# A change to a kernel

A Trainium2 kernel in raw Bass. Each change is traced through the code before it is run; then its result is given, and at the end why.

## The inputs

From the reference program:

~~~python
kernel_name = 'mk_decoder_preln_d1_seqx_r2_1687d3'
~~~

The reference program's inputs, by name, type and shape:

~~~text
x: float32 [16, 100, 512]
ctx_768: float32 [16, 722, 384]
L0_attn_Wq: float32 [512, 512]
L0_attn_bq: float32 [512]
L0_attn_Wk: float32 [512, 512]
L0_attn_bk: float32 [512]
L0_attn_Wv: float32 [512, 512]
L0_attn_bv: float32 [512]
L0_attn_Wo: float32 [512, 512]
L0_attn_bo: float32 [512]
L0_xattn_q_w: float32 [512, 512]
L0_xattn_q_b: float32 [512]
L0_xattn_kv_w: float32 [384, 1024]
L0_xattn_kv_b: float32 [1024]
L0_xattn_proj_w: float32 [512, 512]
L0_xattn_proj_b: float32 [512]
L0_ffn_gate_w: float32 [8, 512]
L0_ffn_gate_b: float32 [8]
L0_ffn_expert_w: float32 [8, 512, 512]
L0_ffn_expert_b: float32 [8, 512]
~~~

## The kernel

This version passes the check below. Parts that the changes do not touch are left out, as marked.

~~~python
from contextlib import ExitStack
import concourse.bass as bass
import numpy as np
from concourse import mybir
F32 = mybir.dt.float32
F16 = mybir.dt.float16
ALU = mybir.AluOpType
ACT = mybir.ActivationFunctionType
AXIS = mybir.AxisListType
P = 128
B, L, D = 16, 100, 512
LC, DC = 722, 384
H, DH = 16, 32
E = 8
T = B * L
KD, KC = D // P, DC // P
HT = P // DH
CT = 6
CW = 128
CLAST = LC - (CT - 1) * CW
LCP = CT * CW
HC = LC // 2
HP = LCP // 2
HV = 2 * DH + 1
VP = HV + 1
PT = 3 * HT * L
GROUPS = H // HT
MSCALE = 2.0 ** -15
WSCALE = 32.0
# ... lines 30 to 33 left out
BANK = 512
KLOW, KHIGH, QLOW, QHIGH = range(4)
PHASES = 5
STEPS = [
# ... lines 38 to 51 left out
    ["T2a", "exp2a", "SO", "CK4"],
    ["T2b", "exp2b", "CK5", "high2a", "low2a", "max_A3", "CK6"],
    ["A3", "OP", "high2b"],
    ["B3", "stats_mid", "max_B3", "CV4", "norm_mid", "CV5", "bias_mid"],
    ["MX3", "X2T", "low2b", "PV1"],
    ["T3a", "exp3a", "stats_x", "CQ", "norm_x", "high3a"],
    ["T3b", "exp3b", "CK7", "split_cq", "PV2", "high3b"],
]
TAIL = ("low3a", "low3b", "PV3", "scale_heads", "TT", "TP")
# ... lines 61 to 67 stand in the diff
EARLY_ROWS = B * L - 2 * L
LATE = 2
TILES = EARLY + LATE
SLOT_TILES = (2 * EARLY_ROWS + E * (P - 1)) // P
SLOTS = SLOT_TILES * P
# ... lines 73 to 76 left out
def turn(t):
    return (sum(tile_rows(t)) - 1) // L + 2
def moved(steps, name, to):
    return [[c for c in step if c != name] + ([name] if h == to else []) for h, step in enumerate(steps)]
# ... lines 81 to 109 stand in the diff
    ([f"ST{j + 2}"] if j + 2 < SLOT_TILES else []) + [f"SM{j}"] + END_EXTRA.get(j + 1, []) for j in range(SLOT_TILES)]
def steps_of(n):
    if n == B - 1:
        return LAST_STEPS
    if n == B:
        return END_STEPS
    every = [list(step) for step in (moved(STEPS, "TP", 7) if n == B - 2 else STEPS)]
    for t in range(EARLY - 1):
        if turn(t) == n:
            for h, name in ((2, "FS"), (3, "FN"), (5, "FX"), (7, "FL")):
                every[h].append(f"{name}{t}")
    extra = GATE_EXTRA if n == B - 2 else {2: ["FG0"], 7: ["BV0", "BV1"]} if n < 0 else {}
    for h, names in extra.items():
        every[h] += names
    return every
# ... lines 125 to 131 stand in the diff
        self.cross, self.prep, self.tail = 0 <= n < B, n < B - 1, n >= 1
        self.steps = [[c for c in step if c[:2] in FFN_KINDS or self._has(c)] for step in steps_of(n)]
        self.order = [c for step in self.steps for c in step if is_chunk(c)]
        self.first = before.first + len(before.order) if before else 0
        self.first_split = before.first_split + sum(c in SPLIT for c in before.order) if before else 0
    def _has(self, name):
        return self.tail if name in TAIL else self.cross if name in CROSS else self.prep
    def bank(self, chunk):
        return (self.done(chunk) - 1) % 4
    def bank_free(self, chunk):
        return self.done(chunk) - 4 if self.done(chunk) > 4 else None
    def done(self, chunk):
        return self.first + self.order.index(chunk) + 1
# ... lines 145 to 153 left out
def build_layer(nc, x, ctx, sWq, sbq, sWk, sbk, sWv, sbv, sWo, sbo, cWq, cbq, cWkv, cbkv, cWp, cbp,
                gW, gb, eW, eb, rope, x2_dram, out):
    with ExitStack() as stack:
        def sb(name, shape, dt=F32):
            return stack.enter_context(nc.sbuf_tensor(name, shape, dt))
        def sem(name):
            return stack.enter_context(nc.semaphore(name))
        bank = sb("bank", [P, 4 * KD * 2 * D + KC * 4 * D + KD * 2 * D + 2 * 2 * KD * LCP + 2 * (4 * PT + P - L)], F16)
# ... lines 162 to 171 left out
        wT_all = bank[:, 0:E * KD * 2 * D].rearrange("p (e k s f) -> p e k s f", e=E, k=KD, s=2)
# ... lines 173 to 221 left out
        psum = stack.enter_context(nc.psum_tensor("psum", [P, 8, BANK], F32))
        score = psum[:, 0:HT]
        filler = [psum[:, b] for b in (6, 7, 4, 5)]
# ... lines 225 to 231 left out
        chunk_ready, chunk_high, chunk_out = sem("chunk_ready"), sem("chunk_high"), sem("chunk_out")
# ... lines 233 to 247 left out
        def split3(pe, out_ap, pairs):
            last = None
            for i, (a, b) in enumerate(pairs):
                for j, (pa, pb) in enumerate(((0, 0), (0, 1), (1, 0))):
                    last = pe.matmul(out_ap, a(pa), b(pb), start=(i == 0 and j == 0),
                                     stop=(i == len(pairs) - 1 and j == 2))
            return last
# ... lines 255 to 262 left out
        xT3 = [early_T if t < EARLY else late_T[t - EARLY] for t in range(TILES)]
# ... lines 264 to 277 left out
        part = ring32["first"], ring32["second"]
        row_sum = ([y_kept[:, i] for i in range(4)] + [cv_all[1].bitcast(F32)[:, i * D:(i + 1) * D] for i in range(6)] +
                   [prob16[1].bitcast(F32)[:, 0:D]])
        STACK = 72
# ... lines 282 to 286 left out
        e_bias_raw = x_norm[1][0:STACK]
# ... lines 288 to 293 left out
        g_raw, g_T, g_bias = sv_space.bitcast(F32)[0:E], sb("g_T", [P, 2, KD, E], F16), sb("g_bias", [P, E])
        gates, picked, first, tie, g_scaled = (
            route_all[:, i * TILES * E:(i + 1) * TILES * E].rearrange("p (t e) -> p t e", e=E) for i in range(5))
        rank = sb("rank", [P, E])
        best = sb("best", [P, TILES])
# ... lines 299 to 305 left out
        slot_f = sb("slot_f", [P, 2, EARLY])
# ... lines 307 to 309 left out
        expert_i = sb("expert_i", [1, SLOT_TILES], mybir.dt.int32)
        after_probs = prob[:].rearrange("p i n -> p (i n)")
        gT_tok = after_probs[0:STACK, 0:TILES * P // 2].bitcast(F16).rearrange("e (t p) -> e t p", t=TILES)
        g_loaded, e_bias_loaded, gates_zeroed = sem("g_loaded"), sem("e_bias_loaded"), sem("gates_zeroed")
        y_loaded = [sem(f"y_loaded{t}") for t in range(TILES)]
        y_stored = sem("y_stored")
        again_loaded = [sem(f"again_loaded{i}") for i in range(4)]
        e_loaded = [sem(f"e_loaded{e}") for e in range(E)]
# ... lines 318 to 325 stand in the diff
        place_consts, picks_ready, first_ready, placed = (
            sem(n) for n in ("place_consts", "picks_ready", "first_ready", "placed"))
        place_step, experts_ready = sem("place_step"), sem("experts_ready")
        ring_zeroed, slots_zeroed = sem("ring_zeroed"), sem("slots_zeroed")
# ... lines 330 to 332 left out
        slot_ready, slot_out = sem("slot_ready"), sem("slot_out")
# ... lines 334 to 337 left out
        y_ready, g_part_set = sem("y_ready"), sem("g_part_set")
        its = {it.n: it for it in iterations()}
# ... lines 340 to 346 left out
        def load_y(sp, t):
# ... lines 348 to 351 left out
            if 2 <= t < EARLY:
                sp.wait_ge(y_stored, 16 * (t - 1))
                sp.wait_ge(chunk_out, its[turn(t - 2)].done(f"FX{t - 2}"))
# ... lines 355 to 357 left out
            sp.wait_ge(f_norm, t + 1)
            sp.dma_start(xn_dram[at:at + n], y_norm[t][0:n]).then_inc(y_stored, 16)
        def load_again(sp, t):
            at, n = tile_rows(t)
# ... lines 362 to 367 stand in the diff
            sp.wait_ge(sum_done, t + 1)
            sp.dma_start(out.rearrange("b l d -> (b l) d")[at:at + n], row_sum[t][0:n])\
              .then_inc(sum_stored[t % 4], 16)
        def load_sum(sp, t):
            sp.dma_start(row_sum[t][0:tile_rows(t)[1]], x2_rows(t)).then_inc(sum_loaded[t], 16)
        def store_late(sp, t):
            at, n = tile_rows(t)
            sp.dma_start(out.rearrange("b l d -> (b l) d")[at:at + n], y[t]).then_inc(late_stored, 16)
        def load_slots(sp, j):
            sp.dma_start(slots[:, j % 4], xs_dram[j * P:(j + 1) * P]).then_inc(slots_loaded[j % 4], 16)
        def store_slots(sp, j):
            sp.wait_ge(slot_out, j + 1)
            sp.dma_start(ys_dram[j * P:(j + 1) * P], slots_out[:, j % 4]).then_inc(slots_stored[j % 4], 16)
        def all_scattered(engine):
            for i in range(4):
                engine.wait_ge(scattered[i], 32 * ((EARLY - i + 3) // 4))
# ... lines 384 to 407 stand in the diff
            else:
                pe.wait_ge(slot_out, j - 3)
            if j == 0:
                pe.wait_ge(experts_ready, 1)
            pe.wait_ge(chunk_out, its[B].done(f"ST{j}"))
            e = pe.value_load(expert_i[0:1, j:j + 1], min_val=0, max_val=E - 1)
            split3(pe, psum[:, j % 4, 0:D], [(lambda p, k=k: slotsT[j % 3][:, p, k],
                                              lambda p, k=k: wT_all[:, bass.ds(e, 1), k, p].rearrange("p e f -> p (e f)"))
                                             for k in range(KD)]).then_inc(slot_ready, 1)
        def act_slots(act, j):
            act.wait_ge(slot_ready, j + 1)
            if j >= 4:
# ... lines 420 to 457 stand in the diff
                dve.wait_ge(g_exp, part + 1)
                step(dve.tensor_reduce(most, g, AXIS.X, ALU.add))
                step(dve.reciprocal(most, most))
                step(dve.tensor_tensor(g, g, over(best), ALU.mult))
            elif stage == 2:
                dve.wait_ge(rank_set, E)
                take_most(g)
                step(dve.tensor_tensor(pick, high, over(best), ALU.is_equal))
                step(dve.scalar_tensor_tensor(low, pick, -4.0, g, ALU.mult, ALU.add))
            else:
                take_most(low)
# ... lines 469 to 475 stand in the diff
            dve.memset(e_bias_raw, 0.0).then_inc(stack_zeroed, 1)
        def dve_stack(dve, part):
            tiles = routed_tiles(part)
# ... lines 479 to 486 stand in the diff
                dve.tensor_copy(gates_stack[:, tiles, DH * i:DH * i + E], gates_high[:, tiles]).then_inc(stacked, 1)
            dve.tensor_tensor(gates_stack[:, tiles, 2 * DH:2 * DH + E], gates[:, tiles], gates_high[:, tiles],
                              ALU.subtract).then_inc(stacked, 1)
        def dve_bias_split(dve):
            dve.wait_ge(e_bias_loaded, 48)
            dve.tensor_copy(e_bias, e_bias_raw).then_inc(eb_high, 1)
            dve.wait_ge(eb_high, 1)
            low = slice(DH, DH + E)
            dve.tensor_tensor(e_bias[low], e_bias_raw[low], e_bias[low], ALU.subtract).then_inc(eb_split, 1)
        def dve_picks(dve):
            tiles = routed_tiles(0)
            dve.tensor_tensor(first_of[:], picked[:, tiles], first[:, tiles], ALU.subtract).then_inc(first_ready, 1)
            dve.wait_ge(place_consts, PLACE_CONSTS)
            rows = tile_rows(EARLY - 1)[1]
            dve.tensor_copy(picked16[:, 0:EARLY - 1], picked[:, 0:EARLY - 1]).then_inc(picks_ready, 1)
            dve.tensor_copy(picked16[0:rows, EARLY - 1], picked[0:rows, EARLY - 1]).then_inc(picks_ready, 1)
        def dve_place(dve, ranks):
            done = [0] if ranks is not None else [10]
            def step(op):
                op.then_inc(place_step, 1)
                done[0] += 1
                dve.wait_ge(place_step, done[0])
# ... lines 509 to 524 left out
            dve.tensor_copy(slot_i[:], slot_f[:]).then_inc(placed, 1)
            assert done[0] == 10
        def place_experts(dve, step):
# ... lines 528 to 531 left out
            for i, pick in enumerate((first_of[:], first[:, routed_tiles(0)])):
                step(dve.tensor_tensor(g_pick[:, i], pick, g_scaled[:, routed_tiles(0)], ALU.mult))
                dve.tensor_reduce(g_part[:, i], g_pick[:, i], AXIS.X, ALU.add).then_inc(g_part_set, 1)
        def ffn_vector(dve):
            def add_parts(t):
                dve.wait_ge(parts_loaded[t], 32)
                s = row_sum[t]
                dve.scalar_tensor_tensor(s, part[0][:, t % 4], g_part[:, 0, t:t + 1], s, ALU.mult, ALU.add)\
                   .then_inc(sum_step, 1)
                dve.wait_ge(sum_step, t + 1)
                dve.scalar_tensor_tensor(s, part[1][:, t % 4], g_part[:, 1, t:t + 1], s, ALU.mult, ALU.add)\
# ... lines 543 to 559 stand in the diff
                pool.wait_ge(placed, 1)
            pool.wait_ge(again_loaded[t % 4], 16 * (t // 4 + 1))
            for i in range(2):
                pool.indirect_dma_start(xs_dram[:, :], bass.IndirectOffsetOnAxis(ap=slot_i[0:n, i, t:t + 1], axis=0),
                                        y_again[t][0:n], None).then_inc(scattered[t % 4], 16)
        def ffn_pool(pool):
            for i in range(4):
                pool.wait_ge(slots_stored[i], 16 * ((SLOT_TILES - i + 3) // 4))
# ... lines 568 to 576 left out
        def ffn_norm(pool, t):
            n = y[t].shape[0]
            if t == EARLY:
                pool.wait_ge(chunk_out, its[B - 1].all_before())
            pool.wait_ge(f_stats, t + 1)
            pool.tensor_scalar(nmean3[0:n, t:t + 1], moments3[0:n, t, 0:1], -1.0, None, ALU.mult).then_inc(f_half, 1)
            pool.tensor_scalar(rstd3[0:n, t:t + 1], moments3[0:n, t, 1:2], EPS, None, ALU.add).then_inc(f_half, 1)
# ... lines 584 to 599 left out
        def sync_iteration(sp, it):
            n = it.n
            if n == 1:
                sp.wait_ge(ring_zeroed, 1)
                sp.dma_start(xs_dram.rearrange("(j p) d -> p j d", p=P),
                             y_kept[:, 0].unsqueeze(1).to_broadcast([P, SLOT_TILES, D])).then_inc(slots_zeroed, 16)
# ... lines 606 to 618 left out
            if it.tail:
                sp.wait_ge(chunk_out, it.done("TP"))
# ... lines 621 to 628 left out
            if n == B - 2:
# ... lines 630 to 632 left out
                sp.wait_ge(chunk_out, it.done(f"FL{EARLY - 1}"))
# ... lines 634 to 639 left out
        def last_loads(sp, it):
            sp.wait_ge(chunk_out, it.all_before())
            sp.wait_ge(exp_done, 2 * GROUPS * (B - 1))
            for e in range(3, E - 1):
# ... lines 644 to 653 stand in the diff
            for j in range(4):
                load_slots(sp, j)
            for j in range(SLOT_TILES):
                if j + 4 < SLOT_TILES:
                    sp.wait_ge(chunk_out, it.done(f"ST{j}"))
                    load_slots(sp, j + 4)
                if j >= 2:
                    store_slots(sp, j - 2)
                if 4 <= j < 4 + EARLY:
                    if j == 4:
                        sp.wait_ge(chunk_out, it.done("PV3"))
# ... lines 665 to 672 stand in the diff
            load_x(sp, 0)
            sp.dma_start(raw[:, 0], sWq.rearrange("(k p) f -> p k f", p=P)).then_inc(raw_loaded[0], 16)
            sp.dma_start(rope_t[:], rope).then_inc(const_loaded, 16)
            for i, b in enumerate((sbq, sbk, cbq, cbkv[0:D], sbv, cbkv[D:2 * D])):
# ... lines 677 to 679 left out
            sp.dma_start(g_bias[:], gb.partition_broadcast(P)).then_inc(const_loaded, 16)
# ... lines 681 to 691 left out
        def pe_chunk(pe, it, name):
# ... lines 693 to 697 left out
            last = None
            kind, i = name[:2], int(name[2:]) if name[2:].isdigit() else 0
            if name in ("X1T", "X2T"):
                pe.wait_ge(norm_done, 2 * m + (1 if name == "X1T" else 2))
                for k in range(KD):
                    last = pe.transpose(f[:, k * L:(k + 1) * L], x_norm[name == "X2T"][0:L, k * P:(k + 1) * P],
                                        ident[0:L, 0:L])
            elif kind == "BV":
# ... lines 706 to 708 left out
                last = split3(pe, f[0:L, 0:D],
                              [(lambda p, k=k: b_value[:, i, p, k:k + 1].to_broadcast([P, L]),
                                lambda p, k=k: w[:, k, p]) for k in range(KD)])
            elif name in ("SQ", "SK", "CQ"):
# ... lines 713 to 716 left out
                for o in range(KD):
                    last = split3(pe, f[:, o * L:(o + 1) * L],
                                  [(lambda p, k=k: w[:, k, p, o * P:(o + 1) * P], lambda p, k=k: xT[:, p, k])
                                   for k in range(KD)])
            elif name == "SV":
                last = split3(pe, f[0:L, 0:D], [(lambda p, k=k: xT[:, p, k], lambda p, k=k: w_self["v"][:, k, p])
                                                for k in range(KD)])
            elif kind == "SS":
# ... lines 725 to 730 left out
                for o in range(KD):
                    for c, (a, b) in enumerate(((QHIGH, KHIGH), (QHIGH, KLOW), (QLOW, KHIGH))):
                        for g, bank in ((i, f), (i + 1, filler[it.bank(other)])):
                            rows = slice(DH * g, DH * (g + 1))
                            last = pe.matmul(bank[0:L, o * L:(o + 1) * L], split_qk[rows, a, o], split_qk[rows, b, o],
                                             start=c == 0, stop=c == 2)
                            if o == KD - 1 and c == 2:
                                last.then_inc(chunk_ready, 1)
                return
            elif kind == "SP":
                pe.wait_ge(s_scaled, 4 * m + i + 1)
                for j in range(4):
                    last = pe.transpose(f[0:L, j * L:(j + 1) * L], s_sc[:, i, j * L:(j + 1) * L], ident[0:L, 0:L])
            elif name == "SO":
                pe.wait_ge(chunk_out, it.done("SP3"))
                for o in range(KD):
                    for j, (pv, pp) in enumerate(((0, 0), (0, 1), (1, 0))):
                        for c in range(HT):
                            last = pe.matmul(f[DH * c:DH * (c + 1), o * L:(o + 1) * L], sv[:, HT * o + c, pv],
                                             s_scT[:, c, (pp * KD + o) * L:(pp * KD + o + 1) * L],
                                             start=j == 0, stop=j == 2)
            elif kind == "MX":
                pe.wait_ge(max_joined, GROUPS * it.n + i + 1)
                last = pe.transpose(f[:, 0:L], c_max[:], ident[0:L, 0:L])
            elif kind == "PV":
                n, odd = (it.n - 1, not it.odd) if i == GROUPS - 1 else (it.n, it.odd)
                pe.wait_ge(prob_low, 2 * (GROUPS * n + i) + 2)
                for c in range(HT):
                    for t in range(CT):
                        r = CLAST if t == CT - 1 else CW
                        for p in range(2):
                            at = ((p * 2 + t // 3) * HT + c) * 3 * L + t % 3 * L
                            last = pe.matmul(f[:, c * HV:(c + 1) * HV], prob16[i % 2][0:r, at:at + P],
                                             cv[odd][0:r, t, HT * i + c, 0:HV],
                                             start=t + p == 0, stop=t + p == CT)
            elif name == "TT":
                pe.wait_ge(c_out_done, it.n)
                for k in range(KD):
                    last = pe.transpose(f[:, k * L:(k + 1) * L], c_out[:, k * P:(k + 1) * P], ident[0:L, 0:L])
            elif name in ("OP", "TP"):
                pe.wait_ge(chunk_out, it.done("SO" if name == "OP" else "TT"))
                w = w_self["o"] if name == "OP" else w_cross["p"]
                rows = oT if name == "OP" else tT
                last = split3(pe, f[0:L, 0:D], [(lambda p, k=k: rows[:, p, k], lambda p, k=k: w[:, k, p])
                                                for k in range(KD)])
            elif kind == "CX":
                pe.wait_ge(ctx_loaded, 16 * 2 * (m + 1))
                k, hf = i // 2, i % 2
                for j in range(3):
                    r = CLAST if 3 * hf + j == CT - 1 else CW
                    last = pe.transpose(f[:, j * CW:j * CW + r], c_raw[0:r, 3 * hf + j, k * P:(k + 1) * P],
                                        ident[0:r, 0:r])
            elif kind == "CK":
# ... lines 784 to 787 left out
                last = split3(pe, f[:, 0:HC],
                              [(lambda p, k=k: w_kv[:, k, p, o * P:(o + 1) * P],
                                lambda p, k=k: cT[:, k, p, hf * HC:(hf + 1) * HC]) for k in range(KC)])
            elif kind == "FG":
                pe.wait_ge(g_loaded, 16)
                for k in range(KD):
                    last = pe.transpose(f[:, k * E:(k + 1) * E], g_raw[:, k * P:(k + 1) * P], ident[0:E, 0:E])
            elif kind == "FW":
                e, k = int(name[2]), int(name[3])
                pe.wait_ge(e_loaded[e], 16)
                for o in range(KD):
                    last = pe.transpose(f[:, o * P:(o + 1) * P], raw_e[e][:, o, k * P:(k + 1) * P], ident[:])
            elif kind == "FX":
                pe.wait_ge(f_norm, i + 1)
                n = y[i].shape[0]
                for k in range(KD):
                    last = pe.transpose(f[:, k * n:(k + 1) * n], y_norm[i][:, k * P:(k + 1) * P], ident[0:n, 0:n])
            elif kind == "ST":
                pe.wait_ge(slots_loaded[i % 4], 16 * (i // 4 + 1))
                for k in range(KD):
# ... lines 808 to 824 stand in the diff
                          start=True, stop=False)
                for t in range(EARLY):
                    last = pe.matmul(f[:, (t + 1) * E:(EARLY + 1) * E].rearrange("p (t e) -> p t e", e=E), ones16[:],
                                     picked16[:, t].unsqueeze(1).to_broadcast([P, EARLY - t, E]),
                                     start=False, stop=t == EARLY - 1)
            elif kind == "FL":
                pe.wait_ge(chunk_out, it.done(f"FX{i}"))
                last = split3(pe, f[0:y[i].shape[0], 0:E],
                              [(lambda p, k=k: xT3[i][:, p, k], lambda p, k=k: g_T[:, p, k]) for k in range(KD)])
            elif kind == "CV":
# ... lines 835 to 838 left out
                last = split3(pe, f[0:r, 0:D],
                              [(lambda p, k=k: cT[:, k, p, i * CW:i * CW + r],
                                lambda p, k=k: w_kv[:, k, p, D:2 * D]) for k in range(KC)])
            last.then_inc(chunk_ready, 1)
        def pe_scores(pe, it, o, hf):
# ... lines 844 to 848 left out
            if hf == 0:
                pe.wait_ge(chunk_out, its[it.n - 1].done(f"CK{2 * o + 1}"))
# ... lines 851 to 856 left out
            for i, (a, b) in enumerate(((0, 0), (0, 1), (1, 0))):
                for c in range(HT):
                    rows = slice(DH * c, DH * (c + 1))
                    last = pe.matmul(score[0:L, c, 0:HC], cq[it.odd][rows, a, o],
                                     split_k[it.odd][rows, b, o, hf * HC:(hf + 1) * HC], start=i == 0, stop=i == 2)
            last.then_inc(score_ready, 1)
        def pe_turned_scores(pe, it, o, part):
            if part == 0:
                pe.wait_ge(chunk_out, it.done(f"MX{o}"))
            else:
                pe.wait_ge(exp_done, 2 * (GROUPS * it.n + o) + 1)
            for j in range(3):
                t = 3 * part + j
                for i, (a, b) in enumerate(((0, 0), (0, 1), (1, 0), (None, None))):
                    for c in range(HT):
                        rows = slice(DH * c, DH * (c + 1))
                        last = pe.matmul(score[:, c, j * L:(j + 1) * L],
# ... lines 874 to 876 left out
            last.then_inc(turned_ready, 1)
# ... lines 878 to 889 left out
        def _(pe):
            pe.wait_ge(ident_done, 2)
            pe.wait_ge(const_loaded, 16 * 10)
            pe.transpose(psum[:, 7, 0:6 * KD], b_rows[:], ident[0:6 * KD, 0:6 * KD]).then_inc(bias_ready_T, 1)
            raw = flat32[:, 0:5 * KD * D].rearrange("p (w k f) -> p w k f", w=5, k=KD)
            for i in range(4 * KD):
# ... lines 896 to 901 left out
                for o in range(KD):
                    last = pe.transpose(psum[:, i % 8, o * P:(o + 1) * P], raw[:, w, o, k * P:(k + 1) * P], ident[:])
                last.then_inc(wT_ready, 1)
# ... lines 905 to 955 left out
        def act_probs_high(act, it, o, part):
            g = GROUPS * it.n + o
            if part == 0 and g >= 2:
                act.wait_ge(chunk_ready, (it if o >= 1 else its[it.n - 1]).done(f"PV{(o - 2) % GROUPS}"))
# ... lines 960 to 962 left out
        def act_iteration(act, it):
            n = it.n
            for h, step in enumerate(it.steps):
                if n < 0 and 1 <= h < 4:
                    w, src, loaded = cross_weights[h - 1]
                    act.wait_ge(loaded, 16)
                    act.activation(w[:, :, 0], src, ACT.Copy, scale=WSCALE).then_inc(w_high, 1)
# ... lines 970 to 994 left out
        def dve_cross_weights(dve, i):
            w, src, _ = cross_weights[i]
            dve.wait_ge(w_high, i + 1)
            dve.scalar_tensor_tensor(w[:, :, 1], src, WSCALE, w[:, :, 0], ALU.mult, ALU.subtract).then_inc(w_low, 1)
        def dve_chunk(dve, it, name):
# ... lines 1000 to 1007 left out
            def low(dst, src, high):
# ... lines 1009 to 1035 left out
            elif name == "OP":
                dve.wait_ge(x_biased, 2 * m + 1)
                if it.tail:
                    dve.wait_ge(chunk_out, it.done("TP"))
# ... lines 1040 to 1065 left out
            elif kind == "FW":
                w = wT_all[:, int(name[2]), int(name[3])]
                op = dve.scalar_tensor_tensor(w[:, 1], f[:, 0:D], WSCALE, w[:, 0], ALU.mult, ALU.subtract)
            elif kind == "FX":
                op = low(xT3[i][:, 1].rearrange("p k t -> p (k t)"), f[:, 0:KD * y[i].shape[0]],
                         xT3[i][:, 0].rearrange("p k t -> p (k t)"))
            elif kind == "ST":
                op = low(slotsT[i % 3][:, 1].rearrange("p k t -> p (k t)"), f[:, 0:KD * P],
                         slotsT[i % 3][:, 0].rearrange("p k t -> p (k t)"))
            elif kind == "FL":
# ... lines 1076 to 1091 stand in the diff
                op = dve.tensor_copy(gT_tok[:, tiles.start:tiles.stop].rearrange("e t p -> e (t p)"),
                                     f[0:STACK, 0:len(tiles) * P])
            elif kind == "BS":
                if i < EARLY:
# ... lines 1096 to 1111 stand in the diff
                op = dve.tensor_copy(best[:, 0:1], slot_f[:, 0, 0:1])
            elif kind == "CV":
                r = CLAST if i == CT - 1 else CW
                op = low(cv_half[odd_m][0:r, i, :, 1], f[0:r, 0:D].rearrange("k (h d) -> k h d", h=H),
                         cv_half[odd_m][0:r, i, :, 0])
            elif kind == "PV":
                heads = f[0:L, 0:HT * HV].rearrange("q (c w) -> q c w", c=HT)
                dve.tensor_reduce(c_out[:, HT * DH * i:HT * DH * (i + 1)].rearrange("q (c d) -> q c d", c=HT),
# ... lines 1120 to 1131 left out
        def dve_stats(dve, src, count):
            if not (count < 1):
                dve.wait_ge(ln_shift, 2 * count)
            dve.bn_stats(stats[0:L], src).then_inc(bn_done, 1)
            dve.wait_ge(bn_done, count + 1)
            dve.bn_aggr(moments[0:L], stats[0:L]).then_inc(stats_done, 1)
        def ffn_stats(dve, t):
# ... lines 1139 to 1141 left out
            else:
                dve.wait_ge(chunk_out, its[B + t - EARLY - 1].done("TP"))
# ... lines 1144 to 1148 left out
        def dve_iteration(dve, it):
            n, m = it.n, it.n + 1
            for h, step in enumerate(it.steps):
                if n < 0 and 1 <= h < 4:
# ... lines 1153 to 1156 left out
                    if h == 3:
                        dve.wait_ge(w_low, 3)
                        for i in range(2):
                            dve.memset(cv[i][:, :, :, 2 * DH:HV], 1.0).then_inc(v_padded, 1)
# ... lines 1161 to 1190 left out
        def dve_self_sums(dve, m, i):
            dve.wait_ge(s_exp, 2 * m + i + 1)
            dve.tensor_reduce(s_sum[:, 8 * i:8 * i + 8],
                              s_sc[:, 2 * i:2 * i + 2].rearrange("q g (j k) -> q (g j) k", j=4),
                              AXIS.X, ALU.add).then_inc(s_sum_done, 1)
# ... lines 1196 to 1205 left out
        def _(dve):
# ... lines 1207 to 1215 left out
            dve.memset(gates, 0.0).then_inc(gates_zeroed, 1)
            for e in range(E):
                dve.memset(rank[:, e:e + 1], float(E - e)).then_inc(rank_set, 1)
# ... lines 1219 to 1227 left out
            for i in range(4 * KD):
                dve.wait_ge(wT_high, i + 1)
                w = w_self["qkvo"[i // KD]]
                dve.scalar_tensor_tensor(w[:, i % KD, 1], psum[:, i % 8], WSCALE, w[:, i % KD, 0],
                                         ALU.mult, ALU.subtract).then_inc(wT_low, 1)
            pipeline(dve, dve_iteration)
            ffn_vector(dve)
        def pool_norm(pool, dst, src, count):
            pool.wait_ge(stats_done, count + 1)
            pool.tensor_scalar(shift[0:L, 0:1], moments[0:L, 0:1], -1.0, None, ALU.mult).then_inc(ln_shift, 1)
            pool.tensor_scalar(shift[0:L, 1:2], moments[0:L, 1:2], EPS, None, ALU.add).then_inc(ln_shift, 1)
            pool.wait_ge(ln_shift, 2 * count + 2)
            pool.tensor_tensor(rstd[0:L], shift[0:L, 1:2], half[0:L], ALU.pow).then_inc(ln_rstd, 1)
            pool.wait_ge(ln_rstd, count + 1)
            pool.tensor_scalar(dst[0:L], src, shift[0:L, 0:1], rstd[0:L, 0:1], ALU.add, ALU.mult)\
                .then_inc(norm_done, 1)
        def pool_bias(pool, src, count, x_bias):
            pool.wait_ge(norm_done, count + 1)
            pool.tensor_tensor(src, src, x_bias[:], ALU.add).then_inc(x_biased, 1)
        def pool_split_q(pool, odd, count):
            pool.tensor_copy(cq[odd][:, 0], tmp_q[:]).then_inc(cq_high, 1)
            pool.wait_ge(cq_high, count + 1)
            pool.tensor_tensor(cq[odd][:, 1], tmp_q[:], cq[odd][:, 0], ALU.subtract).then_inc(cq_split, 1)
        def pool_rotate(pool, it, which, part):
            name = ("SQ", "SK")[which]
            count = 2 * (it.n + 1) + which
            tmp, high, low = ((tmp_q, QHIGH, QLOW), (tmp_k, KHIGH, KLOW))[which]
            rotation = rope_t[:].unsqueeze(1).to_broadcast([P, KD, L])
            if part == 0:
                pool.wait_ge(chunk_out, it.done(name))
                pool.tensor_tensor(split_qk[:, high], tmp[:], rotation, ALU.mult).then_inc(qk_high, 1)
            elif part == 1:
                pool.wait_ge(qk_high, count + 1)
                pool.tensor_tensor(tmp[:], tmp[:], rotation, ALU.mult).then_inc(qk_rotated, 1)
            else:
                pool.wait_ge(qk_rotated, count + 1)
                pool.tensor_tensor(split_qk[:, low], tmp[:], split_qk[:, high], ALU.subtract).then_inc(qk_split, 1)
# ... lines 1265 to 1269 left out
        def pool_self_scale(pool, m, g):
            pool.wait_ge(s_rinv_done, 2 * m + g // 2 + 1)
            probs = s_sc[:, g].rearrange("q (j k) -> q j k", j=4)
            pool.tensor_tensor(probs, probs, s_rinv[:, 4 * g:4 * g + 4].unsqueeze(2).to_broadcast([L, 4, L]),
                               ALU.mult).then_inc(s_scaled, 1)
        def pool_heads_scale(pool, it):
            pool.wait_ge(chunk_out, it.done("PV3"))
# ... lines 1277 to 1380 left out
~~~

## The check

Each version is built for the chip and then run in the instruction-level simulator with its race detector on. The run must end, and the outputs must be finite and agree with the reference within bounds. A version can fail by a data race, a semaphore race, a deadlock, NaN or inf, wrong values, a read of memory that it has not written, or a refusal by the build. The simulator fills memory that was never written with NaN and refuses most reads of bytes that still belong to an earlier tile.

## Change 1, to the kernel above

~~~diff
--- before.py
+++ after.py
@@ -61,7 +61,7 @@
 CROSS = tuple(f"{w}{g}" for w in ("A", "B", "max_A", "max_B", "MX") for g in range(GROUPS)) + ("PV0", "PV1", "PV2") + tuple(
     f"{w}{g}{p}" for w in ("T", "exp", "high", "low") for g in range(GROUPS) for p in "ab" if w != "low" or g < GROUPS - 1)
 CHUNKS = ("X1T", "X2T", "SQ", "SK", "CQ", "SV", "SO", "OP", "TT", "TP")
-CHUNK_KINDS = ("CX", "CK", "CV", "SS", "SP", "MX", "PV", "BV", "FX", "FG", "FW", "FL", "FR", "ST", "GT", "BS", "DD")
+CHUNK_KINDS = ("CX", "CK", "CV", "SS", "SP", "MX", "PV", "BV", "FX", "FG", "FW", "FL", "FR", "ST", "GT", "BS")
 def is_chunk(name):
     return name in CHUNKS or name[:2] in CHUNK_KINDS
 EARLY = 11
@@ -81,29 +81,30 @@
 GATE_EXTRA = {10: ["FS10"], 11: ["FN10"], 12: ["FX10"], 13: ["FL10"], 14: ["RT00", "RE0"], 15: ["RT01"], 16: ["RT02"],
               17: ["RT03", "RP"], 18: ["FR"], 19: ["SC0"]}
 LAST_STEPS = [
-    ["low3a", "A0", "max_A0", "SC1", "FW00", "FW01"],
-    ["B0", "max_B0", "low3b", "FW02", "FW03"],
-    ["MX0", "SC2", "FW10"],
-    ["T0a", "exp0a", "PV3", "FW11", "PL"],
-    ["T0b", "exp0b", "high0a", "GZ", "FW12", "FW13"],
-    ["A1", "max_A1", "low0a", "high0b", "FW20", "FW21"],
-    ["B1", "max_B1", "low0b", "scale_heads", "FW22", "FW23"],
-    ["MX1", "SC3", "FW30", "FW31"],
-    ["T1a", "exp1a", "SC4", "TT", "FW32", "EB"],
-    ["T1b", "exp1b", "high1a", "PV0", "FW33", "FW40", "G30"],
-    ["A2", "max_A2", "low1a", "high1b", "TP", "FS11", "FW41", "FW42"],
-    ["B2", "max_B2", "low1b", "FN11", "FW43", "FW50"],
-    ["MX2", "SC5", "FX11", "FW51", "FW52"],
-    ["T2a", "exp2a", "FL11", "RE1", "SC6", "FW53"],
-    ["T2b", "exp2b", "high2a", "PV1", "DD0", "FW60", "FW61"],
-    ["A3", "max_A3", "low2a", "high2b", "DD1", "FW62"],
-    ["B3", "max_B3", "low2b", "DD2", "FW63", "FW70"],
-    ["MX3", "SC7", "DD3", "FW71"],
-    ["T3a", "exp3a", "SC8", "DD4", "FW72", "FW73", "DD5"],
-    ["T3b", "exp3b", "high3a", "PV2", "high3b", "DD6", "DD7", "G31", "SC9", "SC10"],
+    ["A0", "max_A0", "low3a", "FW00"],
+    ["B0", "max_B0", "low3b"],
+    ["MX0", "FW01", "FW02"],
+    ["T0a", "exp0a", "SC1", "FW03", "FW10"],
+    ["T0b", "exp0b", "PV3", "SC2", "FW11"],
+    ["A1", "max_A1", "high0a", "scale_heads", "SC3", "low0a", "FW12", "FW13"],
+    ["B1", "max_B1", "high0b"],
+    ["MX1", "low0b", "TT", "FW20", "FW21"],
+    ["T1a", "exp1a", "SC4", "TP", "FW22"],
+    ["T1b", "exp1b", "PV0", "SC5", "FW23", "FW30", "GZ"],
+    ["A2", "max_A2", "high1a", "low1a", "FW31", "FW32"],
+    ["B2", "max_B2", "high1b"],
+    ["MX2", "low1b", "FW33", "FW40"],
+    ["T2a", "exp2a", "SC6", "FW41", "FW42"],
+    ["T2b", "exp2b", "PV1", "SC7", "FW43", "FW50"],
+    ["A3", "max_A3", "high2a", "low2a", "FW51", "FW52"],
+    ["B3", "max_B3", "high2b"],
+    ["MX3", "low2b", "FW53", "FW60"],
+    ["T3a", "exp3a", "SC8", "FW61", "FW62"],
+    ["T3b", "exp3b", "PV2", "SC9", "FW63", "FW70", "high3a", "FW71", "high3b", "FW72", "FW73", "SC10", "PL"],
 ]
-END_EXTRA = {2: ["PV3", "scale_heads"], 4: ["GT0"], 5: ["TT"], 6: ["TP", "FS12"], 7: ["GT1", "FN12"], 9: ["FX12"],
-             10: ["FL12"], 11: ["RT20", "RE2"], 12: ["RT21", "GT2"], 13: ["RT22"], 14: ["RT23", "G32"], 16: ["GT3"],
+END_EXTRA = {1: ["EB", "G30"], 2: ["PV3", "scale_heads", "FS11"], 3: ["FN11"], 4: ["GT0"], 5: ["TT", "FX11"],
+             6: ["TP", "FS12"], 7: ["GT1", "FN12", "FL11"], 9: ["FX12"],
+             10: ["FL12"], 11: ["RT10", "RE1"], 12: ["RT11", "GT2"], 13: ["RT12"], 14: ["RT13", "G31"], 16: ["GT3"],
              18: ["BS0", "BS1"], 19: ["BS2"], 20: ["BS3", "BS4"], 21: ["BS5"], 22: ["BS6", "BS7"], 23: ["BS8"],
              24: ["BS9", "BS10"], 25: ["BS11", "BS12"]}
 END_STEPS = [["low3a", "low3b", "ST0", "ST1"]] + [
@@ -125,7 +126,7 @@
 SPLIT = ("X1T", "SV", "SP0", "SP1", "SP2", "SP3", "SO", "X2T", "TT") + tuple(
     [f"MX{g}" for g in range(GROUPS)] + [f"CX{c}" for c in range(6)] + ["FG0"] + [f"FW{e}{k}" for e in range(E) for k in range(KD)] + [f"FX{t}" for t in range(TILES)] + [f"CK{c}" for c in range(8)] + [f"CV{c}" for c in range(6)] +
     [f"ST{j}" for j in range(SLOT_TILES)])
-FFN_KINDS = ("FS", "FN", "FX", "FL", "FG", "FW", "FR", "RT", "RE", "RP", "PL", "SC", "ST", "SM", "BV", "GZ", "EB", "G3", "GT", "BS", "DD")
+FFN_KINDS = ("FS", "FN", "FX", "FL", "FG", "FW", "FR", "RT", "RE", "RP", "PL", "SC", "ST", "SM", "BV", "GZ", "EB", "G3", "GT", "BS")
 class Iteration:
     def __init__(self, n, before):
         self.n, self.odd, self.before = n, n % 2 == 1, before
@@ -318,8 +319,7 @@
         f_bn, f_stats, f_half, f_rstd, f_norm = (sem(n) for n in ("f_bn", "f_stats", "f_half", "f_rstd", "f_norm"))
         route, g_exp = sem("route"), sem("g_exp")
         stack_zeroed, stack_high, stacked = sem("stack_zeroed"), sem("stack_high"), sem("stacked")
-        eb_high, eb_split, late_logits, first_late_done = (
-            sem(n) for n in ("eb_high", "eb_split", "late_logits", "first_late_done"))
+        eb_high, eb_split = sem("eb_high"), sem("eb_split")
         y_done = sem("y_done")
         late_stored = sem("late_stored")
         rank_set = sem("rank_set")
@@ -362,6 +362,8 @@
             if t >= 4:
                 sp.wait_ge(scattered[t % 4], 32 * (t // 4))
             sp.dma_start(y_again[t][0:n], xn_dram[at:at + n]).then_inc(again_loaded[t % 4], 16)
+        ORDER = [(e, t) for e in range(E) for t in range(EARLY, TILES)]
+        FIRST_SUM = 3
         PLACE_CONSTS = 8
         def store_sum(sp, t):
             at, n = tile_rows(t)
@@ -384,24 +386,21 @@
         def ffn_sync(sp):
             for t in range(EARLY):
                 store_sum(sp, t)
-                if t == 7:
-                    sp.wait_ge(y_done, E)
-                    store_late(sp, TILES - 1)
+            for t in range(EARLY, TILES):
+                sp.wait_ge(y_done, len(ORDER) - (TILES - 1 - t))
+                store_late(sp, t)
             for i in range(4):
                 sp.wait_ge(sum_stored[i], 16 * ((EARLY - i + 3) // 4))
             sp.wait_ge(late_stored, 16 * LATE)
         def ffn_tensor(pe):
-            for e in range(E):
-                if e < 4:
-                    pe.wait_ge(slot_out, SLOT_TILES - 3 + e)
+            for i, (e, t) in enumerate(ORDER):
+                if i < 4:
+                    pe.wait_ge(slot_out, SLOT_TILES - 3 + i)
                 else:
-                    pe.wait_ge(y_done, e - 3)
-                if e == 0:
-                    pe.wait_ge(chunk_out, its[B].done(f"FX{TILES - 1}"))
-                pe_dense(pe, psum[0:L, (SLOT_TILES + e) % 4, 0:D], e, TILES - 1).then_inc(y_ready, 1)
-        def pe_dense(pe, out_ap, e, t):
-            return split3(pe, out_ap, [(lambda p, k=k: xT3[t][:, p, k], lambda p, k=k: wT_all[:, e, k, p])
-                                       for k in range(KD)])
+                    pe.wait_ge(y_done, i - 3)
+                split3(pe, psum[0:L, (SLOT_TILES + i) % 4, 0:D],
+                       [(lambda p, k=k: xT3[t][:, p, k], lambda p, k=k: wT_all[:, e, k, p])
+                        for k in range(KD)]).then_inc(y_ready, 1)
         def pe_slots(pe, j):
             if j < 4:
                 pe.wait_ge(exp_done, 2 * GROUPS * B)
@@ -420,38 +419,28 @@
                 act.wait_ge(slots_stored[j % 4], 16 * (j // 4))
             act.activation(slots_out[:, j % 4], psum[:, j % 4], ACT.Copy).then_inc(slot_out, 1)
         def routed_tiles(part):
-            return slice(0, EARLY) if part == 0 else slice(EARLY + part - 1, EARLY + part)
-        def route_space(part):
-            if part == 1:
-                f = filler[its[B - 1].bank(f"FL{EARLY}")]
-                return [f[0:L, 8 * E + i * E:8 * E + (i + 1) * E].unsqueeze(1) for i in range(3)]
-            return [a[:, routed_tiles(part)] for a in (gates, first, tie)]
+            return slice(0, EARLY) if part == 0 else slice(EARLY, TILES)
         def act_route(act, part):
             act.wait_ge(route, ROUTED * part + 2)
-            g = route_space(part)[0]
-            act.activation(g, g, ACT.Exp).then_inc(g_exp, 1)
+            act.activation(gates[:, routed_tiles(part)], gates[:, routed_tiles(part)], ACT.Exp).then_inc(g_exp, 1)
         def dve_route(dve, part, stage):
             tiles, count = routed_tiles(part), routed_tiles(part).stop - routed_tiles(part).start
             done = [ROUTED * part + (0, 2, 5, 11)[stage]]
-            r = L if part == 1 else P
             def step(op):
                 op.then_inc(route, 1)
                 done[0] += 1
                 dve.wait_ge(route, done[0])
             def over(a):
-                return a[0:r, tiles].unsqueeze(2).to_broadcast([r, count, E])
+                return a[:, tiles].unsqueeze(2).to_broadcast([P, count, E])
             def take_most(src):
                 step(dve.tensor_reduce(most, src, AXIS.X, ALU.max))
                 step(dve.tensor_tensor(high, src, over(best), ALU.is_ge))
-                step(dve.tensor_tensor(high, high, rank[0:r].unsqueeze(1).to_broadcast([r, count, E]), ALU.mult))
+                step(dve.tensor_tensor(high, high, rank[:].unsqueeze(1).to_broadcast([P, count, E]), ALU.mult))
                 step(dve.tensor_reduce(most, high, AXIS.X, ALU.max))
-            g, high, low = route_space(part)
-            pick, most = picked[0:r, tiles], best[0:r, tiles]
+            g, pick, high, low = gates[:, tiles], picked[:, tiles], first[:, tiles], tie[:, tiles]
+            most = best[:, tiles]
             if stage == 0:
-                if part == 1:
-                    dve.wait_ge(late_logits, 1)
-                else:
-                    dve.wait_ge(chunk_out, its[B if part else B - 2].done(f"FL{tiles.stop - 1}"))
+                dve.wait_ge(chunk_out, its[B if part else B - 2].done(f"FL{tiles.stop - 1}"))
                 step(dve.tensor_reduce(most, g, AXIS.X, ALU.max))
                 step(dve.tensor_tensor(g, g, over(best), ALU.subtract))
             elif stage == 1:
@@ -469,7 +458,7 @@
                 step(dve.tensor_tensor(high, high, over(best), ALU.is_equal))
                 step(dve.tensor_tensor(pick, pick, high, ALU.add))
                 step(dve.tensor_tensor(g, g, pick, ALU.mult))
-                step(dve.tensor_scalar(g_scaled[0:r, tiles], g, 1.0 / WSCALE, None, ALU.mult))
+                step(dve.tensor_scalar(g_scaled[:, tiles], g, 1.0 / WSCALE, None, ALU.mult))
                 assert done[0] == ROUTED * (part + 1)
         def dve_stack_zero(dve):
             dve.memset(gates_stack, 0.0).then_inc(stack_zeroed, 1)
@@ -479,8 +468,6 @@
             dve.wait_ge(route, ROUTED * (part + 1))
             if part == 0:
                 dve.wait_ge(stack_zeroed, 2)
-            if part == 1:
-                dve.wait_ge(chunk_out, its[B - 1].done(f"FL{EARLY}"))
             dve.tensor_copy(gates_high[:, tiles], gates[:, tiles]).then_inc(stack_high, 1)
             dve.wait_ge(stack_high, part + 1)
             for i in range(2):
@@ -543,17 +530,14 @@
                    .then_inc(sum_done, 1)
             dve.wait_ge(chunk_out, ALL_CHUNKS)
             dve.wait_ge(g_part_set, 2)
-            late = y[TILES - 1]
-            for e in range(E):
-                dve.wait_ge(y_ready, e + 1)
-                if e > 0:
-                    dve.wait_ge(y_done, e)
-                dve.scalar_tensor_tensor(late, psum[0:L, (SLOT_TILES + e) % 4, 0:D], g_scaled[0:L, TILES - 1, e:e + 1],
-                                         late, ALU.mult, ALU.add).then_inc(y_done, 1)
-                if e >= 1:
-                    add_parts(e - 1)
-            for t in range(E - 1, EARLY):
-                add_parts(t)
+            for i, (e, t) in enumerate(ORDER):
+                dve.wait_ge(y_ready, i + 1)
+                if i >= LATE:
+                    dve.wait_ge(y_done, i + 1 - LATE)
+                dve.scalar_tensor_tensor(y[t], psum[0:L, (SLOT_TILES + i) % 4, 0:D], g_scaled[0:L, t, e:e + 1], y[t],
+                                         ALU.mult, ALU.add).then_inc(y_done, 1)
+                if FIRST_SUM <= i < FIRST_SUM + EARLY:
+                    add_parts(i - FIRST_SUM)
         def pool_scatter(pool, t):
             n = tile_rows(t)[1]
             if t == 0:
@@ -644,10 +628,9 @@
                 load_expert(sp, e)
             for t in range(4, EARLY):
                 load_again(sp, t)
-                if t == 6:
-                    sp.wait_ge(stack_zeroed, 2)
-                    for i in range(3):
-                        sp.dma_start(e_bias_raw[DH * i:DH * i + E], eb).then_inc(e_bias_loaded, 16)
+            sp.wait_ge(stack_zeroed, 2)
+            for i in range(3):
+                sp.dma_start(e_bias_raw[DH * i:DH * i + E], eb).then_inc(e_bias_loaded, 16)
         def end_loads(sp, it):
             all_scattered(sp)
             sp.wait_ge(chunk_out, its[B - 1].done("FW73"))
@@ -665,8 +648,6 @@
                     load_sum(sp, j - 4)
             for j in range(SLOT_TILES - 2, SLOT_TILES):
                 store_slots(sp, j)
-            sp.wait_ge(chunk_out, it.done("BS11"))
-            store_late(sp, EARLY)
         @block.sync
         def _(sp):
             raw = flat32[:, 0:5 * KD * D].rearrange("p (w k f) -> p w k f", w=5, k=KD)
@@ -808,17 +789,13 @@
                     last = pe.transpose(f[:, k * P:(k + 1) * P], slots[:, i % 4, k * P:(k + 1) * P], ident[:])
             elif kind == "GT":
                 tiles = range(4 * i, min(4 * i + 4, TILES))
-                pe.wait_ge(stacked, 3 * sum(routed_tiles(p).start < tiles.stop for p in range(3)))
+                pe.wait_ge(stacked, 3 * sum(routed_tiles(p).start < tiles.stop for p in range(2)))
                 for t in tiles:
                     last = pe.transpose(f[0:STACK, t % 4 * P:(t % 4 + 1) * P], gates_stack[:, t], ident[:])
             elif kind == "BS":
                 pe.wait_ge(chunk_out, it.done(f"GT{i // 4}"))
                 pe.wait_ge(eb_split, 1)
                 last = pe.matmul(f[:, 0:D], gT_tok[:, i], e_bias, start=True, stop=True)
-            elif kind == "DD":
-                pe.wait_ge(chunk_out, it.done(f"FX{EARLY}"))
-                pe.wait_ge(chunk_out, it.done(f"FW{i}3"))
-                last = pe_dense(pe, f[0:L, 0:D], i, EARLY)
             elif kind == "FR":
                 pe.wait_ge(picks_ready, 2)
                 pe.matmul(f[:, 0:(EARLY + 1) * E], before16[:], picked16[:].rearrange("p t e -> p (t e)"),
@@ -1076,16 +1053,8 @@
                 r = y[i].shape[0]
                 if i == 0:
                     dve.wait_ge(gates_zeroed, 1)
-                if i == EARLY:
-                    g = route_space(1)[0]
-                    dve.scalar_tensor_tensor(g, f[0:r, 0:E].unsqueeze(1), 1.0 / WSCALE, g_bias[0:r].unsqueeze(1),
-                                             ALU.mult, ALU.add).then_inc(late_logits, 1)
-                    for stage in range(4):
-                        dve_route(dve, 1, stage)
-                    op = dve.tensor_copy(gates[0:r, i:i + 1], g)
-                else:
-                    op = dve.scalar_tensor_tensor(gates[0:r, i], f[0:r, 0:E], 1.0 / WSCALE, g_bias[0:r],
-                                                  ALU.mult, ALU.add)
+                op = dve.scalar_tensor_tensor(gates[0:r, i], f[0:r, 0:E], 1.0 / WSCALE, g_bias[0:r],
+                                              ALU.mult, ALU.add)
             elif kind == "GT":
                 tiles = range(4 * i, min(4 * i + 4, TILES))
                 dve.wait_ge(prob_low, 2 * GROUPS * B)
@@ -1096,16 +1065,7 @@
                     dve.wait_ge(sum_loaded[i], 16)
                     op = dve.tensor_tensor(row_sum[i], f[:, 0:D], row_sum[i], ALU.add)
                 else:
-                    if i == EARLY:
-                        dve.wait_ge(first_late_done, E)
                     op = dve.tensor_tensor(y[i], f[0:L, 0:D], y[i], ALU.add)
-            elif kind == "DD":
-                if i > 0:
-                    dve.wait_ge(first_late_done, i)
-                dve.scalar_tensor_tensor(y[EARLY], f[0:L, 0:D], g_scaled[0:L, EARLY, i:i + 1], y[EARLY],
-                                         ALU.mult, ALU.add).then_inc(first_late_done, 1)
-                dve.wait_ge(first_late_done, i + 1)
-                op = dve.tensor_copy(best[:, 0:1], slot_f[:, 0, 0:1])
             elif kind == "FR":
                 dve_place(dve, f[:, 0:(EARLY + 1) * E].rearrange("p (t e) -> p t e", e=E))
                 dve.wait_ge(placed, 1)
~~~

### Trace

1. The diff, hunk by hunk.
- `CHUNK_KINDS`, `FFN_KINDS`: "DD" goes.
- `LAST_STEPS` (iteration B-1): FW, SC, PL and GZ are moved; FS11 to FL11, RE1, EB, G30, G31 and DD0 to DD7 leave.
- `END_EXTRA` (iteration B): gains EB, G30, FS11, FN11, FX11, FL11; RT2x, RE2, G32 become RT1x, RE1, G31. GT0 to GT3 keep keys 4, 7, 12, 16.
- Semaphores `late_logits`, `first_late_done` go.
- `ORDER` (16 pairs) and `FIRST_SUM` = 3 are new.
- `ffn_sync`, `ffn_tensor`, `ffn_vector`: the dense experts run for both late tiles after the slots, in PSUM banks (SLOT_TILES + i) % 4.
- `routed_tiles`: part 1 becomes tiles 11 and 12 together; `route_space` goes.
- `dve_route`, `act_route`: SBUF `gates`, `first`, `tie`, all P rows.
- `dve_stack`: the part 1 wait goes.
- `last_loads`, `end_loads`: the bias load is moved after t = 10, and the early store of tile 11 goes.
- `pe_chunk`, `dve_chunk`: `range(3)` becomes `range(2)` in GT, and the FL, BS and DD branches are cut.

2. Constants. EARLY = 11, LATE = 2, TILES = 13, EARLY_ROWS = 1400. SLOT_TILES = (2800 + 8 * 127) // 128 = 3816 // 128 = 29. `END_STEPS` has a first step, then 29 steps for j = 0 to 28; step j takes `END_EXTRA.get(j + 1, [])`, so key 29 would be the last and key 25 lies inside.

3. Removed names. `late_logits` and `first_late_done` were waited on in `dve_route`, in BS and in DD; each of those waits is cut in the diff. `pe_dense` had two callers, both cut. `store_late(sp, EARLY)` is cut from `end_loads` and replaced by the loop in `ffn_sync`. `late_stored` is still waited for at 16 * LATE = 32, and two stores give 32. That balances.

4. Tile 11 moved into iteration B. `ffn_stats` waits on `its[B + t - EARLY - 1].done("TP")`; for t = 11 this is `its[B - 1]`, whose TP is at step 8, and for t = 12 it is `its[B]`, TP at key 6. FS12 is listed after TP in key 6. `ffn_norm` waits f_stats 12, then 13. FX11 at key 5 follows FN11 at key 3, and FL11 at key 7 waits on `it.done("FX11")`, which now resolves in iteration B. FX12 and FL12 are at 9 and 10. These are in order.

5. Routing, part 1. RT10 waits on `its[B if part else B - 2].done(f"FL{tiles.stop - 1}")`, which is FL12 of iteration B, key 10; RT10 is at key 11. FL11 precedes FL12 in chunk order, so both tiles' logits are in `gates`. Rows 100 to 127 hold `dve.memset(gates, 0.0)`, with a wait on `gates_zeroed` at FL0, so the P-row operands read written bytes. RE1 waits route ROUTED + 2, the two steps of stage 0; RT11 waits g_exp 2. Stages follow at keys 11, 12, 13, 14, and G31 at 14 waits route 2 * ROUTED, which RT13 in the same step completes.

6. The stack and its transposes. Who increments `stacked`? `dve_stack` does: two copies in the `for i in range(2)` loop and one subtract, so 3 per part. G30 at key 1 brings it to 3; G31 at key 14 brings it to 6. No other printed line increments it.

The PE wait is `pe.wait_ge(stacked, 3 * sum(routed_tiles(p).start < tiles.stop for p in range(2)))`. Starts are now 0 and 11.
- GT0: tiles 0 to 3, stop 4; 0 < 4 only: 3.
- GT1: tiles 4 to 7, stop 8: 3.
- GT2: tiles 8 to 11, stop 12; 0 < 12 and 11 < 12: 6.
- GT3: tile 12, stop 13: 6.
GT0 at key 4 and GT1 at key 7 are met by G30. GT3 at key 16 is after G31. GT2 stands at key 12 and needs 6, while G31 stands at key 14.

7. Is that a cycle, or merely a PE stall until the DVE comes round? GT2 is also a DVE chunk: `dve.tensor_copy(gT_tok[:, tiles.start:tiles.stop]...` reads the PSUM bank that the PE transposes fill, so it must follow GT2's `chunk_ready`. The DVE then has in its program: GT2 (key 12), RT12 (13), RT13 and G31 (14). The PE holds at GT2 for `stacked` 6, the DVE holds at GT2 for the transposes, and G31 is behind it on the same DVE. The Trainium skill page on PSUM states that the VectorE queue is strict FIFO, so G31 cannot overtake the held copy.

8. Could the DVE take chunks later than other work of the same step? The body of `dve_iteration` is partly left out (1161 to 1190), and so is the start of `dve_chunk`. The printed schedule bounds any such lag: FL12 is a chunk at key 10, and RT10 at key 11 waits on the DVE for its chunk_out. FL12's evacuation is itself a DVE op (`dve.scalar_tensor_tensor(gates[0:r, i], ...)`), so the DVE must do a chunk of step h before the routing of step h + 1, else the wait would never be met. The same holds for FL10 at 13 and RT00 at 14 in `GATE_EXTRA`. Applied here, GT2 of key 12 is done before RT12 of key 13, and hence before G31 of key 14. The cycle stays.

9. Why the former schedule had none: part 1 was tile 11 alone, stacked by G31 in iteration B-1, and part 2 started at 12, so GT2 (stop 12) counted parts 0 and 1 only. Its 6 was there before iteration B, and G32 at 14 fed only GT3 at 16. Merging tile 11 into the late part made GT2 depend on the late stack without moving its key.

10. The remaining places. `ffn_tensor`: 16 products, banks (29 + i) % 4; i = 0 uses bank 1 and waits slot_out 26, which frees slot 25 (25 % 4 = 1). i = 4 waits y_done 1, and i = 15 waits 12, whose op 11 shared its bank. `xT3` of tile 12 is covered by the chunk_out wait on ST28 in `pe_slots`, later than FX12 in chunk order. `ffn_vector`: op i waits y_done i - 1, so the previous update of the same y[t] (i - 2) is finished. add_parts runs for i = 3 to 13, t = 0 to 10, eleven tiles. `store_late` waits y_done 15 for tile 11 and 16 for tile 12. One unordered increment was looked for there: all y_done increments come from the DVE.

11. The bias load and `last_loads`. After load_again(10), which needs scattered[2] at 64 (SC6, step 13), the SP waits stack_zeroed 2 from GZ at step 9. EB at key 1 of iteration B then waits 48. SC7 to SC10 need only loads up to t = 10, already issued ahead. PL after SC10 still precedes PE's `experts_ready` wait in iteration B. No cycle appears in these.

12. Weighing. The circle through PE GT2, DVE GT2 and DVE G31 is independent of timing and met on every schedule. No printed line shows an earlier race; moves in `LAST_STEPS` over left-out aliasing remain the lesser doubt. The forecast is a deadlock in iteration B at GT2, with PE waiting for `stacked` to reach 6 while it stays at 3.

Verdict before the run: it deadlocks (chance of passing: 4 in 100).

### Result

The version deadlocked.

~~~text
DeadlockException: Deadlock detected!
simulate(): machine quiescent with 13 timeline(s) still parked — deadlock:
  Core 0: DVE waits for PE, PE waits for DVE.
  Core 0: DVE is stuck at I-28410 (EventSemaphore, just before kernel.py:1061): chunk_ready (Sem119) is 814 and must be >= 815. PE I-21780 (Matmult, kernel.py:794) would add 1, but comes 3 instructions after I-21777, where PE is stuck; 29 more instructions would add to it.
  Core 0: PE is stuck at I-21777 (Matmult, kernel.py:794): stacked (Sem192) is 3 and must be >= 6. DVE I-28448 (TensorCopy, kernel.py:474) would add 1, but comes 21 instructions after I-28410, where DVE is stuck; 2 more instructions would add to it.
  Core 0: PL is stuck at I-29933 (EventSemaphore, just before kernel.py:558): slots_stored0 (Sem214) is 48 and must be >= 128. SP I-354 (DMACopy, kernel.py:382) would add 16, but comes 1 instruction after I-352, where SP is stuck; 4 more instructions would add to it.
  Core 0: ACT is stuck at I-25416 (EventSemaphore, just before kernel.py:920): chunk_ready (Sem119) is 814 and must be >= 816. PE I-21780 (Matmult, kernel.py:794) would add 1, but comes 3 instructions after I-21777, where PE is stuck; 29 mo
~~~

## Trying a fix

Steps 6 and 7 found it: PE is stuck at `stacked` 3 of 6 in GT2, DVE at `chunk_ready` 814 of 815, and the missing `stacked` increment comes 21 DVE instructions later. GT2 must follow G31; key 16, beside GT3, keeps the merged late routing.

~~~diff
--- before.py
+++ after.py
@@ -105,5 +105,5 @@
 END_EXTRA = {1: ["EB", "G30"], 2: ["PV3", "scale_heads", "FS11"], 3: ["FN11"], 4: ["GT0"], 5: ["TT", "FX11"],
              6: ["TP", "FS12"], 7: ["GT1", "FN12", "FL11"], 9: ["FX12"],
-             10: ["FL12"], 11: ["RT10", "RE1"], 12: ["RT11", "GT2"], 13: ["RT12"], 14: ["RT13", "G31"], 16: ["GT3"],
+             10: ["FL12"], 11: ["RT10", "RE1"], 12: ["RT11"], 13: ["RT12"], 14: ["RT13", "G31"], 16: ["GT2", "GT3"],
              18: ["BS0", "BS1"], 19: ["BS2"], 20: ["BS3", "BS4"], 21: ["BS5"], 22: ["BS6", "BS7"], 23: ["BS8"],
              24: ["BS9", "BS10"], 25: ["BS11", "BS12"]}
~~~

G31 at key 14 lifts `stacked` to 6 before DVE meets GT2 at key 16, the distance GT3 already had. GT2 still precedes BS8 at key 23, and banks and counts follow the chunk order by themselves. GT0 and GT1 need only G30. The remaining risk is a fault hidden behind the deadlock, in the sums or the dense loop over `ORDER`, or an alias in left-out lines; this is the smaller weight. Chance of passing: 85 in 100.

The patched version passed the check.

The run confirms that moving GT2 behind G31 removes the cycle and that no second fault was hidden behind it in this check; the patched version was not run on a chip. The patch cures the fault and keeps the merged routing of tiles 11 and 12. It gives up GT2's earlier place, four keys before. No other printed consumer of `stacked` stands ahead of the increments it needs.

## Why change 1 failed

A wait can be met only if none of the increments that it needs stands, on an in-order stream, behind an instruction that waits, directly or through other streams, for the consumer itself. The code shows it with two such streams: PE waits at GT2 for the increments of G31, and G31 stands on DVE behind the copy that waits for GT2. Before the change, tile 11 was a part of its own, stacked in iteration B-1. A chip would hang too: the Trainium skill page on hangs lists unsatisfiable semaphore waits as a cause (not run).

The trace in hindsight. The forecast was right. Steps 6 and 7 decided it, and step 9 gives the true former protection; all three hold. Step 8 inferred the DVE chunk order because part of `dve_iteration` is left out; the point where DVE stuck, ahead of G31's copy, agrees with it. Step 12's doubt about left-out aliasing after the moves in `LAST_STEPS` is answered, for this check, by the patched version, which edits only `END_EXTRA`. The trace named no second fault, and the run showed none.

To carry over. When work items are regrouped and the count of a wait follows the groups, recompute that wait for each consumer, and check that none of the increments it needs stands behind an instruction that waits, directly or through another engine, for that consumer.
